# Stacked graph attention layers over batched graphs with layer normalisation

A Trainium2 kernel in raw Bass, and a series of changes to it. Each change is traced through the code, then its result is given.

The kernel runs additive attention, then `column_attention`, then `multi_head_attention`, over `nb` batches of `n` nodes. The slices of `psT` up to `2 * HALF` and of `work2` up to `2048 + n` within 3072 columns fix `n` at 1024, so a batch has eight tiles of 128 rows. Each phase is a set of per-engine programs: sync loads adjacency, GpSimd builds masks, the tensor engine transposes and multiplies, the vector engine finds masked maxima and normalises, and the scalar engine applies exponentials. In `column_attention` and `multi_head_attention`, `pipeline` issues each stage a fixed number of steps behind the first. Buffers rotate over a few slots, and counting semaphores order every reuse.

## The inputs

The reference program's inputs, by name, type and shape:

~~~text
x: float32 [8, 1024, 64]
adj: int32 [8, 1024, 1024]
L0_gnn_W1: float32 [64, 128]
L0_gnn_W2: float32 [64]
L1_gnn_U2: float32 [64, 64]
L1_gnn_W2: float32 [64, 64]
L1_gnn_yita: float32 [64, 1]
L1_gnn_beta: float32 [1, 1]
L1_gnn_linW: float32 [64, 64]
L1_gnn_linb: float32 [64]
L2_gnn_W1: float32 [64, 64]
L2_gnn_b1: float32 [64]
L2_gnn_a1: float32 [64]
L2_gnn_ba1: float32 [1]
L2_gnn_a2: float32 [64]
L2_gnn_ba2: float32 [1]
L3_gnn_Wq: float32 [64, 512]
L3_gnn_bq: float32 [512]
L3_gnn_Wk: float32 [64, 512]
L3_gnn_bk: float32 [512]
L3_gnn_Wv: float32 [64, 512]
L3_gnn_bv: float32 [512]
L3_gnn_edge_bias: float32 [5, 8]
L3_gnn_Wp: float32 [512, 64]
L3_gnn_bp: float32 [64]
~~~

## The kernel

This version passes the check below. Parts that the changes do not touch are left out, as marked.

~~~python
import numpy as np
from contextlib import ExitStack
import concourse.bass as bass
from concourse import mybir
F32 = mybir.dt.float32
BF16 = mybir.dt.bfloat16
I32 = mybir.dt.int32
ALU = mybir.AluOpType
ACT = mybir.ActivationFunctionType
P = 128
C = 64
HALF = 512
NEG = -1.0e30
LOWEST = -3.0e38
EPS = 1e-5
GAT_SLOPE = 0.2
L2_SLOPE = 0.01
GROUPS = 16
SLOTS = 4
def act_share(g):
    return (3,) if g % 2 == 0 else (2, 3)
ACT_PER_TILE = sum(len(act_share(g)) for g in range(GROUPS))
DVE_PER_TILE = 4 * GROUPS - ACT_PER_TILE
# ... lines 24 to 27 left out
def project_nodes(nc, src, dst, lin, w_a, w_b, w_t, X, B2, A2, TB, work, ident, nb, n):
# ... lines 29 to 31 left out
    with ExitStack() as ctx:
        sem = lambda s: ctx.enter_context(nc.semaphore(s))
        pX = ctx.enter_context(nc.psum_tensor(f"{lin}pX", [C, n], F32))
        pB = ctx.enter_context(nc.psum_tensor(f"{lin}pB", [P, n], F32))
        pA = ctx.enter_context(nc.psum_tensor(f"{lin}pA", [P, n // 2], F32))
        pT = ctx.enter_context(nc.psum_tensor(f"{lin}pT", [P, n], F32))
# ... lines 38 to 42 left out
        def _(act):
            for signal in (staged, b_out, t_out,):
                act.sem_inc(signal, 1)
            with act.Fori(0, nb) as b:
                act.wait_ge(transposed, b + 1)
                act.activation(xs, X[:, bass.ds(b * tiles * C, tiles * C)], ACT.Copy).then_inc(staged, 1)
                act.wait_ge(b_made, b + 2)
                act.activation(B2[:, bass.ds(b * n, n)], pB[:, :], ACT.Copy).then_inc(b_out, 1)
                if w_t is not None:
                    act.wait_ge(t_made, b + 2)
                    act.activation(TB[:, bass.ds(b * n, n)], pT[:, :], ACT.Copy).then_inc(t_out, 1)
        @block.vector
        def _(dve):
            for signal in (xT_ready, a_out,):
                dve.sem_inc(signal, 1)
            with dve.Fori(0, nb) as b:
                dve.wait_ge(transposed, b + 2)
                dve.wait_ge(a_made, b + 1)
                dve.tensor_copy(xT, pX[:, :]).then_inc(xT_ready, 1)
                dve.wait_ge(a_made, b + 2)
                dve.tensor_copy(A2[:, bass.ds(b * (n // 2), n // 2)], pA[:, :]).then_inc(a_out, 1)
# ... lines 64 to 91 left out
def additive_attention(nc, name, adj, X, XN, B2, A2, TB, w_sel, hidden, adj_in, mask, Z, PT, small, ident,
                       lin, nb, n):
    tiles = n // P
    T = nb * tiles
    rows = n // 2
    with ExitStack() as ctx:
        sem = lambda s: ctx.enter_context(nc.semaphore(name + s))
        psS = [ctx.enter_context(nc.psum_tensor(f"{name}psS{i}", [P, n], F32)) for i in range(2)]
        psT = ctx.enter_context(nc.psum_tensor(f"{name}psT", [P, n], F32))
        psO = ctx.enter_context(nc.psum_tensor(f"{name}psO", [P, HALF], F32))
        psU = ctx.enter_context(nc.psum_tensor(f"{name}psU", [P, HALF], F32))
# ... lines 103 to 116 left out
        def xt(k):
            return X[:, bass.ds(k * C, C)]
        block = ctx.enter_context(nc.Block())
        @block.sync
        def _(sp):
            def load(k, slot):
                sp.dma_start(adj_in[:, slot, :], adj[bass.ds(k * P, P), :]).then_inc(adj_loaded[slot], 16)
            load(0, 0)
            load(1, 1)
            with sp.Fori(1, T // 2) as m:
                for slot in range(2):
                    sp.wait_ge(mask_raw, 2 * m + slot - 1)
                    load(2 * m + slot, slot)
        @block.gpsimd
        def _(gp):
            def make_mask(k, m, slot, first):
# ... lines 133 to 136 left out
                gp.tensor_scalar(mask[:, slot, :], adj_in[:, slot, :], 0.0, NEG,
                                 ALU.is_le, ALU.mult).then_inc(mask_raw, 1)
                if TB is not None:
                    gp.wait_ge(mask_raw, k + 1)
                    gp.tensor_tensor(mask[:, slot, :], mask[:, slot, :],
                                     TB[:, bass.ds((k // tiles) * n, n)], ALU.add).then_inc(mask_ready, 1)
            def inverse_deviation(k):
                gp.wait_ge(var_ready, k + 1)
                gp.nop(nofuse=True)
                gp.tensor_scalar(vare, mv[:, 1:2], EPS, 1.0, ALU.add, ALU.mult).then_inc(eps_added, 1)
                gp.wait_ge(eps_added, k + 1)
                gp.tensor_tensor(rstd, vare, halfc, ALU.pow).then_inc(rstd_ready, 1)
# ... lines 149 to 157 left out
        def _(act):
            def hidden_units(k, first):
                made = 0
                for g in range(GROUPS):
                    for q in act_share(g):
                        if not (first and g < SLOTS) and q == act_share(g)[0]:
                            act.wait_ge(hid_used, k * GROUPS + g - SLOTS + 1)
                        pair = (k // tiles) * rows + (k % tiles) * (P // 2) + GROUPS * q + g
                        act.activation(hidden[:, g % SLOTS, q, :], B2[:, bass.ds((k // tiles) * n, n)], ACT.Relu,
                                       bias=A2[:, bass.ds(pair, 1)]).then_inc(hid_act, 1)
                        made += 1
                    yield g
            def exponentials(k):
                act.wait_ge(max_ready, k + 1)
                act.activation(Z[:, :], Z[:, :], ACT.Exp, bias=negm, accum_out=den).then_inc(probs_ready, 1)
            def copy_turned(k):
                act.wait_ge(probs_turned, k + 1)
                act.wait_ge(agg_ready, k)
                act.activation(PT[:, 0:HALF], psT[:, 0:HALF], ACT.Copy).then_inc(turned_act, 1)
            def copy_u(k):
                act.wait_ge(u_turned, k + 1)
                act.activation(uT, psU[0:C, 0:P], ACT.Copy).then_inc(uT_ready, 1)
            posts = {5: exponentials, 8: copy_turned}
            if lin is not None:
                posts[13] = copy_u
            def tile(k, first, post):
                for g in hidden_units(k, first):
                    if post and g in posts:
                        posts[g](k - 1)
            tile(0, True, False)
            tile(1, False, True)
            with act.Fori(1, T // 2) as m:
                for slot in range(2):
                    tile(2 * m + slot, False, True)
            for g in sorted(posts):
                posts[g](T - 1)
        @block.vector
        def _(dve):
            steps = 3 if lin is None else 7
            def hidden_units(k, first):
                for g in range(GROUPS):
                    if not (first and g < SLOTS):
                        dve.wait_ge(hid_used, k * GROUPS + g - SLOTS + 1)
                    for q in range(4):
# ... lines 202 to 204 left out
                        dve.tensor_scalar(hidden[:, g % SLOTS, q, :], B2[:, bass.ds((k // tiles) * n, n)],
                                          A2[:, bass.ds(pair, 1)], 0.0, ALU.add, ALU.max).then_inc(hid_dve, 1)
                    yield g
            def masked_max(k, par):
                dve.wait_ge(hid_used, (k + 1) * GROUPS)
                dve.wait_ge(mask_ready, k + 1)
                dve.wait_ge(probs_turned, k)
                dve.nop(nofuse=True)
                dve.tensor_tensor_reduce(out=Z[:, :], in0=psS[par][:, :], in1=mask[:, par, :], scale=1.0,
                                         scalar=LOWEST, op0=ALU.add, op1=ALU.max, accum_out=mx).then_inc(mask_used, 1)
                dve.wait_ge(mask_used, k + 1)
                dve.wait_ge(probs_ready, k)
                dve.tensor_scalar(negm, mx, -1.0, None, ALU.mult).then_inc(max_ready, 1)
            def copy_turned(k, par):
                dve.wait_ge(probs_turned, k + 1)
                dve.tensor_copy(PT[:, HALF:n], psT[:, HALF:n]).then_inc(turned_dve, 1)
            def step(k, i, ins):
                ins.then_inc(dve_step, 1)
                dve.wait_ge(dve_step, k * steps + i + 1)
            def norm_in(k, i):
                step(k, i, dve.bn_stats(stats, y))
                dve.nop(nofuse=True)
                dve.bn_aggr(mv, stats).then_inc(var_ready, 1)
            def layer_norm(k, par):
                dve.wait_ge(rstd_ready, k + 1)
                dve.tensor_scalar(XN[:, bass.ds(k * C, C)], y, mv[:, 0:1], rstd,
                                  ALU.subtract, ALU.mult).then_inc(x_written, 1)
            def weighted_plain(k, par):
                dve.wait_ge(agg_ready, k + 1)
                dve.wait_ge(x_written, k)
# ... lines 235 to 237 left out
                norm_in(k, 2)
            def weighted_lin(k, par):
                dve.wait_ge(agg_ready, k + 1)
                step(k, 0, dve.reciprocal(rden, den))
# ... lines 242 to 244 left out
                dve.scalar_tensor_tensor(out=agg, in0=xt(k), scalar=lin["beta1"], in1=agg,
                                         op0=ALU.mult, op1=ALU.add).then_inc(u_ready, 1)
            def after_lin(k, par):
                dve.wait_ge(lin_ready, k + 1)
                dve.wait_ge(x_written, k)
                step(k, 3, dve.tensor_tensor(y, psU[:, P:P + C], lin["bias"], ALU.add))
                step(k, 4, dve.scalar_tensor_tensor(out=y, in0=y, scalar=GAT_SLOPE, in1=y,
                                                    op0=ALU.mult, op1=ALU.max))
                step(k, 5, dve.tensor_tensor(y, y, xt(k), ALU.add))
                norm_in(k, 6)
            if lin is None:
                posts = {3: masked_max, 8: copy_turned, 12: weighted_plain, 14: layer_norm}
            else:
                posts = {3: masked_max, 8: copy_turned, 11: weighted_lin, 14: after_lin, 15: layer_norm}
            def tile(k, first, post, par):
                for g in hidden_units(k, first):
                    if post and g in posts:
                        posts[g](k - 1, 1 - par)
            tile(0, True, False, 0)
            tile(1, False, True, 1)
            with dve.Fori(1, T // 2) as m:
                for slot in range(2):
                    tile(2 * m + slot, False, True, slot)
# ... lines 268 to 270 left out
        def _(pe):
# ... lines 272 to 297 left out
            if lin is not None:
                posts[9] = turn_u
                posts[11] = linear
            def tile(k, par, first, post):
                if not first:
                    pe.wait_ge(mask_used, k - 1)
# ... lines 304 to 322 left out
HEADS = 8
PAIRS = HEADS // 2
EDGE_TYPES = 5
def multi_head_attention(nc, adj, out, w, X, buf, ident, nb, n):
    tiles = n // P
    STEPS = tiles * HEADS
    BODY = 2 * HEADS
    UNITS = STEPS // 2
    K, V, Q, xs, xT = buf["K"], buf["V"], buf["Q"], buf["xs"], buf["xT"]
    adj_in, maskf, biased, Z, PT = buf["adj_in"], buf["maskf"], buf["biased"], buf["Z"], buf["PT"]
    rinv, R, OT, y, yn = buf["rinv"], buf["R"], buf["OT"], buf["y"], buf["yn"]
    small = buf["small"]
    mx = lambda k: small[:, 16 + k % 8:17 + k % 8]
    negm = lambda k: small[:, 24 + k % 8:25 + k % 8]
    den = lambda k: small[:, 32 + k % 8:33 + k % 8]
    low = lambda k: small[:, 40 + k % 8:41 + k % 8]
    mv, vare, rstd, halfc, stats = small[:, 4:6], small[:, 6:7], small[:, 7:8], small[:, 8:9], small[:, 10:16]
    with ExitStack() as ctx:
        sem = lambda s: ctx.enter_context(nc.semaphore("m3" + s))
        psS = [ctx.enter_context(nc.psum_tensor(f"m3S{i}", [P, n], F32)) for i in range(2)]
        psT = ctx.enter_context(nc.psum_tensor("m3T", [P, n], F32))
        psO = ctx.enter_context(nc.psum_tensor("m3O", [P, HALF], F32))
        psQ = ctx.enter_context(nc.psum_tensor("m3Q", [P, PAIRS, P], F32))
        psR, psY = psQ[:, 0, :], psQ[:, 1, 0:C]
        staged, x_turned, xT_ready, k_made, k_out, v_made, v_out = (
# ... lines 348 to 359 left out
        def pipeline(eng, stages):
            deepest = max(lag for lag, _, _, _ in stages)
            bodies = STEPS // BODY
            def at(d, s, first, tail):
                for lag, every, phase, what in stages:
                    i = s - lag
                    if tail and i >= 0:
                        continue
                    if i >= 0:
                        dd, ss = d, i
                    elif first:
                        continue
                    else:
                        dd, ss = d - 1, i + BODY
                    if every == 1 or ss % every == phase:
                        what(dd, ss)
            for s in range(BODY):
                at(0, s, True, False)
            with eng.Fori(1, bodies) as d:
                for s in range(BODY):
                    at(d, s, False, False)
            for s in range(deepest):
                at(bodies, s, False, True)
# ... lines 383 to 387 left out
        def _(sp):
            for signal in (stored[0], stored[1]):
                sp.sem_inc(signal, 1)
            with sp.Fori(0, nb) as b:
                def load(d, s):
                    t = s // HEADS
                    sp.wait_ge(bias_ready, before(b, STEPS, d, BODY, s, HEADS))
                    sp.dma_start(adj_in[:, t, :], adj[bass.ds((b * tiles + d * 2 + t) * P, P), :]
                                 ).then_inc(adj_loaded[t], 16)
                def store(d, s):
                    t = s // HEADS
                    sp.wait_ge(y_ready, before(b, tiles, d, 2, t + 1, 0))
                    sp.dma_start(out[bass.ds((b * tiles + d * 2 + t) * P, P), :], yn[:, t, :]).then_inc(stored[t], 16)
                pipeline(sp, [(0, HEADS, 0, load), (13, HEADS, HEADS - 1, store)])
            for t in range(2):
                sp.wait_ge(stored[t], 16 * nb * tiles // 2 + 1)
        @block.gpsimd
        def _(gp):
            for signal in (mask_ready, bias_ready, eps_added, rstd_ready):
                gp.sem_inc(signal, 1)
            with gp.Fori(0, nb) as b:
                def make_mask(d, s):
                    t = s // HEADS
                    gp.wait_ge(adj_loaded[t], b * (8 * tiles) + d * 16 + 16)
                    gp.wait_ge(bias_ready, before(b, STEPS, d, BODY, s, 0))
                    gp.nop(nofuse=True)
                    gp.tensor_scalar(maskf[:, :], adj_in[:, t, :], 0.0, NEG, ALU.is_le, ALU.mult).then_inc(mask_ready, 1)
                    gp.wait_ge(mask_ready, before(b, tiles, d, 2, t + 1, 0))
                def add_bias(d, s):
                    gp.wait_ge(max_ready, before(b, STEPS, d, BODY, s, 1))
                    gp.nop(nofuse=True)
                    h = s % HEADS
                    gp.tensor_scalar(biased[:, s % 2, :], maskf[:, :], w["edge8"][:, h:h + 1], 1.0,
                                     ALU.add, ALU.mult).then_inc(bias_ready, 1)
                def inverse_deviation(d, s):
                    k = before(b, tiles, d, 2, s // HEADS + 1, 0)
                    gp.wait_ge(var_ready, k)
                    gp.nop(nofuse=True)
                    gp.tensor_scalar(vare, mv[:, 1:2], EPS, 1.0, ALU.add, ALU.mult).then_inc(eps_added, 1)
                    gp.wait_ge(eps_added, k)
                    gp.tensor_tensor(rstd, vare, halfc, ALU.pow).then_inc(rstd_ready, 1)
                pipeline(gp, [(0, HEADS, 0, make_mask), (0, 1, 0, add_bias), (12, HEADS, HEADS - 1, inverse_deviation)])
# ... lines 430 to 518 left out
        def _(act):
            for signal in (staged, k_out, probs_ready, copied, r_ready):
                act.sem_inc(signal, 1)
            with act.Fori(0, nb) as b:
                act.wait_ge(x_turned, b + 1)
                act.activation(xs, X[:, bass.ds(b * tiles * C, tiles * C)], ACT.Copy).then_inc(staged, 1)
                for h in range(PAIRS):
                    act.wait_ge(k_made, b * PAIRS + h + 2)
                    act.activation(K[:, h, :], psS[h % 2][:, :], ACT.Identity, bias=w["bk"][:, h:h + 1]).then_inc(k_out, 1)
                def exponentials(d, s):
                    act.wait_ge(leaky_ready, before(b, STEPS, d, BODY, s + 1, 0))
                    act.wait_ge(inverted, before(b, UNITS, d, BODY // 2, s // 2, 3))
                    act.activation(Z[:, s % 4, :], Z[:, s % 4, :], ACT.Exp, bias=negm(s),
                                   accum_out=den(s)).then_inc(probs_ready, 1)
                def copy_turned(d, s):
                    act.wait_ge(turned, before(b, STEPS, d, BODY, s + 1, 0))
                    act.wait_ge(weighed, before(b, UNITS, d, BODY // 2, s // 2, 1))
                    act.activation(PT[:, s % 4, :], psT[:, :], ACT.Copy).then_inc(copied, 1)
                def copy_norm(d, s):
                    u = s // 2
                    act.wait_ge(normed, before(b, UNITS, d, BODY // 2, u + 1, 0))
                    act.wait_ge(o_ready, before(b, UNITS, d, BODY // 2, u, 0))
                    act.activation(R, psR, ACT.Copy).then_inc(r_ready, 1)
                pipeline(act, [(6, 2, 1, copy_norm), (2, 1, 0, exponentials), (3, 1, 0, copy_turned)])
        @block.vector
        def _(dve):
            for signal in (xT_ready, v_out, q_ready, max_ready, low_ready, leaky_ready, inverted, inv_ready, o_ready, y_step, var_ready, y_ready):
                dve.sem_inc(signal, 1)
            with dve.Fori(0, nb) as b:
                dve.wait_ge(x_turned, b + 2)
                dve.tensor_copy(xT, psT[0:C, :]).then_inc(xT_ready, 1)
                for j in range(tiles):
                    dve.wait_ge(v_made, b * tiles + j + 2)
                    dve.tensor_tensor(V[:, j, :], psT[:, (j % 2) * HALF:(j % 2 + 1) * HALF], w["bv"],
                                      ALU.add).then_inc(v_out, 1)
                def copy_queries(d, s):
                    t = s // HEADS
                    dve.wait_ge(q_made, before(b, tiles, d, 2, t + 1, 0))
                    dve.wait_ge(scored, before(b, STEPS, d, BODY, s, HEADS))
                    dve.tensor_tensor(Q[:, t, :, :], psQ[:, :, :], w["bq"].to_broadcast([P, PAIRS, P]),
                                      ALU.add).then_inc(q_ready, 1)
                def masked_leaky(d, s):
                    k1 = before(b, STEPS, d, BODY, s + 1, 0)
# ... lines 562 to 565 left out
                    dve.tensor_tensor_reduce(out=Z[:, s % 4, :], in0=psS[s % 2][:, :], in1=biased[:, s % 2, :],
                                             scale=w["scale"], scalar=LOWEST, op0=ALU.add, op1=ALU.max,
                                             accum_out=mx(s)).then_inc(max_ready, 1)
                    dve.wait_ge(max_ready, k1)
                    dve.tensor_scalar(low(s), mx(s), -GAT_SLOPE, None, ALU.mult).then_inc(low_ready, 1)
                    dve.wait_ge(low_ready, k1)
                    dve.scalar_tensor_tensor(out=negm(s), in0=mx(s), scalar=-1.0, in1=low(s),
                                             op0=ALU.mult, op1=ALU.min)
                    dve.scalar_tensor_tensor(out=Z[:, s % 4, :], in0=Z[:, s % 4, :], scalar=GAT_SLOPE,
                                             in1=Z[:, s % 4, :], op0=ALU.mult, op1=ALU.max).then_inc(leaky_ready, 1)
                def invert(d, s):
                    u = s // 2
                    dve.wait_ge(probs_ready, before(b, STEPS, d, BODY, s + 1, 0))
                    dve.wait_ge(normed, before(b, UNITS, d, BODY // 2, u, 1))
                    at = 32 + (s - 1) % 8
                    dve.reciprocal(buf["rd"][:, u % 2, :], small[:, at:at + 2]).then_inc(inverted, 1)
                    dve.wait_ge(inverted, before(b, UNITS, d, BODY // 2, u + 1, 0))
                    dve.tensor_copy(rinv[:, u % 2, :].rearrange("p (e c) -> p e c", c=C),
                                    buf["rd"][:, u % 2, :].rearrange("p (e o) -> p e o", o=1).to_broadcast([P, 2, C])
                                    ).then_inc(inv_ready, 1)
                def normalise(d, s):
# ... lines 587 to 589 left out
                    dve.wait_ge(projected, before(b, tiles, d, 2, t, 1))
                    dve.tensor_tensor(OT[:, t, h, :], psO[:, 0:P], R, ALU.mult).then_inc(o_ready, 1)
                def norm_in(d, s):
                    t = s // HEADS
                    y1 = before(b, 3 * tiles, d, 6, 3 * t + 1, 0)
                    dve.wait_ge(projected, before(b, tiles, d, 2, t + 1, 0))
                    dve.tensor_tensor(y, psY, w["bp"], ALU.add).then_inc(y_step, 1)
                    dve.wait_ge(y_step, y1)
                    dve.tensor_tensor(y, y, X[:, bass.ds((b * tiles + d * 2 + t) * C, C)], ALU.add).then_inc(y_step, 1)
                    dve.wait_ge(y_step, y1 + 1)
                    dve.bn_stats(stats, y).then_inc(y_step, 1)
# ... lines 601 to 603 left out
                def norm_out(d, s):
                    t = s // HEADS
                    dve.wait_ge(rstd_ready, before(b, tiles, d, 2, t + 1, 0))
                    dve.wait_ge(stored[t], b * (8 * tiles) + d * 16 + 1)
                    dve.tensor_scalar(yn[:, t, :], y, mv[:, 0:1], rstd, ALU.subtract, ALU.mult).then_inc(y_ready, 1)
                pipeline(dve, [(7, 2, 1, normalise), (0, HEADS, 0, copy_queries), (11, HEADS, HEADS - 1, norm_in),
                               (13, HEADS, HEADS - 1, norm_out), (5, 2, 1, invert), (1, 1, 0, masked_leaky)])
def load_constants(nc, ins, loads, zeros, ident, identb, small):
    with ExitStack() as ctx:
        sem = lambda s: ctx.enter_context(nc.semaphore(s))
# ... lines 614 to 616 left out
        def _(sp):
            sp.wait_ge(zeroed, len(zeros))
            for dst, src in loads:
                sp.dma_start(dst, src).then_inc(loaded, 16)
            sp.wait_ge(loaded, 16 * len(loads))
        @block.vector
        def _(dve):
            for z in zeros:
                dve.memset(z, 0.0).then_inc(zeroed, 1)
        @block.gpsimd
        def _(gp):
            gp.memset(ident, 0.0).then_inc(made, 1)
            gp.memset(identb, 0.0).then_inc(made, 1)
            gp.wait_ge(made, 2)
            gp.affine_select(out=ident, in_=ident, compare_op=ALU.not_equal, fill=1.0, base=0,
                             pattern=[[-1, P]], channel_multiplier=1)
            gp.affine_select(out=identb, in_=identb, compare_op=ALU.not_equal, fill=1.0, base=0,
                             pattern=[[-1, P]], channel_multiplier=1)
            gp.memset(small[:, 8:9], -0.5)
def build(nc, a, out, nb, n, stages=4):
    tiles = n // P
    adj = a["adj"]
    with ExitStack() as ctx:
        sb = lambda name, shape, dt=F32: ctx.enter_context(nc.sbuf_tensor(name, shape, dt))
        X = [sb("x_even", [P, nb * tiles * C]), sb("x_odd", [P, nb * tiles * C])]
        ident, identb, small = sb("ident", [P, P]), sb("identb", [P, P], BF16), sb("small", [P, 320])
        with ExitStack() as gat:
            sg = lambda name, shape, dt=F32: gat.enter_context(nc.sbuf_tensor(name, shape, dt))
            B2, A2 = sg("B2", [P, nb * n]), sg("A2", [P, nb * n // 2])
            TB = sg("TB", [P, nb * n])
            hidden = sg("hidden", [P, SLOTS, 4, n])
            adj_in, mask = sg("adj_in", [P, 2, n], I32), sg("mask", [P, 2, n])
            Z, PT = sg("Z", [P, n]), sg("PT", [P, n])
# ... lines 650 to 673 left out
        if stages == 2:
            store_rows(nc, X[0], out, nb * tiles)
            return
        with ExitStack() as l2:
            sg = lambda name, shape, dt=F32: l2.enter_context(nc.sbuf_tensor(name, shape, dt))
            F2 = sg("F2", [P, n])
            F2B, F1, SEQ = sg("F2B", [P, nb * n]), sg("F1", [P, nb * tiles]), sg("SEQ", [P, nb * tiles * C])
            RET, work = sg("RET", [C, nb * n]), sg("work2", [P, 3072])
            adj_in, maskb = sg("adj_in2", [P, 2, n], I32), sg("maskb", [P, 2, n], BF16)
            U, Y = sg("U", [P, 2, n]), sg("Y", [P, 4, n])
            w1, b1col, b1row, a1 = sg("w1", [C, C]), sg("b1col", [C, 1]), sg("b1row", [P, 1, C]), sg("a1", [C, 1])
            a2 = sg("a2", [C, 1])
            a2B, ba1, ba2 = sg("a2B", [C, P]), sg("ba1", [P, 1]), sg("ba2", [P, 1])
            w = dict(W1=w1[:, :], b1col=b1col[:, :], b1row=b1row[:, :, :], a1=a1[:, :], a2B=a2B[:, :],
                     ba1=ba1[:, :], ba2=ba2[:, :])
            load_weights(nc, "w2", [(w1[:, :], a["L2_gnn_W1"]), (b1col[:, :], a["L2_b1col"]),
                              (b1row[:, 0, :], a["L2_b1row"].to_broadcast([P, C])), (a1[:, :], a["L2_a1col"]),
                              (a2[:, :], a["L2_a2col"]),
                              (ba1[:, :], a["L2_ba1"].to_broadcast([P, 1])),
# ... lines 693 to 700 left out
        with ExitStack() as l3:
            sg = lambda name, shape, dt=F32: l3.enter_context(nc.sbuf_tensor(name, shape, dt))
            buf = dict(K=sg("K", [P, PAIRS, n]), V=sg("V", [P, tiles, HEADS * C]), Q=sg("Q", [P, 2, PAIRS, P]),
                       xs=sg("xs", [P, tiles * C])[:, :], xT=sg("xT", [C, n])[:, :],
                       adj_in=sg("adj_in3", [P, 2, n], I32), maskf=sg("maskf", [P, n]), biased=sg("biased", [P, 2, n]),
                       Z=sg("Z3", [P, 4, n]), PT=sg("PT3", [P, 4, n]), rd=sg("rd", [P, 2, 2]),
# ... lines 707 to 722 left out
def load_weights(nc, name, loads, spread=()):
    with ExitStack() as ctx:
        loaded = ctx.enter_context(nc.semaphore(name + "_loaded"))
        block = ctx.enter_context(nc.Block())
        @block.sync
        def _(sp):
            for dst, src in loads:
                sp.dma_start(dst, src).then_inc(loaded, 16)
            sp.wait_ge(loaded, 16 * len(loads))
        @block.vector
        def _(dve):
            dve.wait_ge(loaded, 16 * len(loads))
            for dst, src in spread:
                dve.tensor_copy(dst, src)
# ... lines 737 to 740 left out
        def _(dve):
            dve.tensor_scalar(edge8[:, :, :], edge8[:, :, :], float(C) ** 0.5, None, ALU.mult)
def layer1_constants(nc, loads, w_sel, w_t, ycol, beta):
    with ExitStack() as ctx:
        loaded, scaled = ctx.enter_context(nc.semaphore("w1_loaded")), ctx.enter_context(nc.semaphore("w1_scaled"))
        block = ctx.enter_context(nc.Block())
        @block.sync
        def _(sp):
            for dst, src in loads:
                sp.dma_start(dst, src).then_inc(loaded, 16)
            sp.wait_ge(loaded, 16 * len(loads))
        @block.vector
        def _(dve):
            dve.tensor_scalar(w_sel[:, :], w_sel[:, :], 1.0 - GAT_SLOPE, None, ALU.mult)
            dve.memset(w_t[:, :], GAT_SLOPE).then_inc(scaled, 1)
            dve.wait_ge(scaled, 1)
            dve.tensor_scalar(w_t[:, :], w_t[:, :], ycol[:, :], None, ALU.mult)
            dve.tensor_scalar(beta[:, :], beta[:, :], 1.0, None, ALU.add)
def store_rows(nc, X, out, tiles):
    with ExitStack() as ctx:
        stored = ctx.enter_context(nc.semaphore("stored"))
        block = ctx.enter_context(nc.Block())
        @block.sync
        def _(sp):
            sp.dma_start(out.rearrange("(t p) c -> p t c", p=P),
                         X[:, :].rearrange("p (t c) -> p t c", c=C)).then_inc(stored, 16)
            sp.wait_ge(stored, 16)
# ... lines 768 to 789 left out
def project_layer2(nc, w, X, F2B, F1, SEQ, work, ident, nb, n):
    tiles = n // P
    xs, xT, seqT = work[:, 0:tiles * C], work[0:C, 1024:1024 + n], work[0:C, 2048:2048 + n]
    with ExitStack() as ctx:
        sem = lambda s: ctx.enter_context(nc.semaphore("p2" + s))
        pX = ctx.enter_context(nc.psum_tensor("p2X", [C, n], F32))
        pT = ctx.enter_context(nc.psum_tensor("p2T", [C, n], F32))
        pF = ctx.enter_context(nc.psum_tensor("p2F", [P, n], F32))
        pS = ctx.enter_context(nc.psum_tensor("p2S", [P, tiles * C], F32))
        p1 = ctx.enter_context(nc.psum_tensor("p21", [P, HALF], F32))
# ... lines 800 to 804 left out
        def _(act):
            for signal in (staged, seqT_out, f2_out,):
                act.sem_inc(signal, 1)
            with act.Fori(0, nb) as b:
                act.wait_ge(transposed, b + 1)
                act.activation(xs, X[:, bass.ds(b * tiles * C, tiles * C)], ACT.Copy).then_inc(staged, 1)
                act.wait_ge(seqT_made, b + 2)
                act.wait_ge(f_made, b + 1)
                act.activation(seqT, pT[:, :], ACT.Identity, bias=w["b1col"]).then_inc(seqT_out, 1)
                act.wait_ge(f_made, b + 2)
                act.activation(F2B[:, bass.ds(b * n, n)], pF[:, :], ACT.Identity, bias=w["ba2"]).then_inc(f2_out, 1)
        @block.vector
        def _(dve):
            for signal in (xT_ready, seq_out, f1_out,):
                dve.sem_inc(signal, 1)
            with dve.Fori(0, nb) as b:
                dve.wait_ge(transposed, b + 2)
                dve.wait_ge(seq_made, b + 1)
                dve.tensor_copy(xT, pX[:, :]).then_inc(xT_ready, 1)
                dve.wait_ge(seq_made, b + 2)
                dve.tensor_tensor(SEQ[:, bass.ds(b * tiles * C, tiles * C)].rearrange("p (t c) -> p t c", c=C),
                                  pS[:, :].rearrange("p (t c) -> p t c", c=C),
                                  w["b1row"].to_broadcast([P, tiles, C]), ALU.add).then_inc(seq_out, 1)
                dve.wait_ge(f_made, b + 2)
                dve.tensor_scalar(F1[:, bass.ds(b * tiles, tiles)], p1[:, 0:tiles], w["ba1"], None,
                                  ALU.add).then_inc(f1_out, 1)
        @block.tensor
        def _(pe):
# ... lines 833 to 862 left out
def column_attention(nc, adj, F2B, F2, F1, SEQ, RET, adj_in, maskb, U, Y, small, identb, nb, n):
    tiles = n // P
    T = nb * tiles
    with ExitStack() as ctx:
        sem = lambda s: ctx.enter_context(nc.semaphore("c2" + s))
        pM = [ctx.enter_context(nc.psum_tensor(f"c2M{i}", [P, n], BF16)) for i in range(2)]
        pR = ctx.enter_context(nc.psum_tensor("c2R", [C, n], F32))
        adj_loaded = [sem(f"adj_loaded{i}") for i in range(2)]
        mask_ready, mask_turned, max_ready, shifted = (
            sem("mask_ready"), sem("mask_turned"), sem("max_ready"), sem("shifted"))
        leaky_ready, probs_ready, seq_scaled, summed, ret_out = (
            sem("leaky_ready"), sem("probs_ready"), sem("seq_scaled"), sem("summed"), sem("ret_out"))
        mask_binary = sem("mask_binary")
        dve_step, inverted, f2_ready = sem("dve_step"), sem("inverted"), sem("f2_ready")
        col = lambda i, par: small[:, 16 + 2 * i + par:17 + 2 * i + par]
        scaled = [small[:, 64:128], small[:, 128:192]]
        block = ctx.enter_context(nc.Block())
        def pipeline(eng, stages):
            deepest = max(lag for lag, _ in stages)
            def at(b, j, first):
                for lag, what in stages:
                    if j >= lag:
                        what(b, j - lag, first and j == lag)
                    elif not first:
                        what(b - 1, j - lag + tiles, False)
            for j in range(tiles):
                at(0, j, True)
            if nb > 1:
                with eng.Fori(1, nb) as b:
                    for j in range(tiles):
                        at(b, j, False)
            for j in range(deepest):
                for lag, what in stages:
                    if j < lag:
                        what(nb - 1, j - lag + tiles, False)
        @block.sync
        def _(sp):
            def load(b, j, first):
                if not (isinstance(b, int) and b == 0 and j < 2):
                    sp.wait_ge(mask_ready, b * tiles + j - 1)
                sp.dma_start(adj_in[:, j % 2, :].rearrange("p (t c) -> p t c", c=P),
                             adj[bass.ds(b * n, n), j * P:(j + 1) * P].rearrange("(t p) c -> p t c", p=P)
                             ).then_inc(adj_loaded[j % 2], 16)
            pipeline(sp, [(0, load)])
        @block.gpsimd
        def _(gp):
            def make_mask(b, j, first):
                gp.wait_ge(adj_loaded[j % 2], 16 * (b * (tiles // 2) + j // 2 + 1))
                if not (isinstance(b, int) and b == 0 and j < 2):
                    gp.wait_ge(mask_turned, b * tiles + j - 1)
                gp.nop(nofuse=True)
                gp.tensor_scalar(maskb[:, j % 2, :], adj_in[:, j % 2, :], 1.0, 0.0,
                                 ALU.min, ALU.max).then_inc(mask_binary, 1)
                gp.wait_ge(mask_binary, b * tiles + j + 1)
                gp.nop(nofuse=True)
                gp.tensor_scalar(maskb[:, j % 2, :], maskb[:, j % 2, :], -NEG, NEG,
                                 ALU.mult, ALU.add).then_inc(mask_ready, 1)
            pipeline(gp, [(0, make_mask)])
        @block.tensor
        def _(pe):
            def turn(b, j, first):
                pe.wait_ge(mask_ready, b * tiles + j + 1)
                if not (isinstance(b, int) and b == 0 and j < 2):
                    pe.wait_ge(max_ready, b * tiles + j - 1)
                pe.nop(nofuse=True)
                for t in range(tiles):
                    last = pe.transpose(pM[j % 2][:, t * P:(t + 1) * P], maskb[:, j % 2, t * P:(t + 1) * P], identb)
                last.then_inc(mask_turned, 1)
            def weigh(b, j, first):
                pe.wait_ge(seq_scaled, b * tiles + j + 1)
                if j == 0:
                    pe.wait_ge(ret_out, b)
                for h in range(n // HALF):
                    last = pe.matmul(pR[:, h * HALF:(h + 1) * HALF], scaled[j % 2],
                                     Y[:, j % 4, h * HALF:(h + 1) * HALF], start=j == 0, stop=j == tiles - 1)
                last.then_inc(summed, 1)
            pipeline(pe, [(0, turn), (2, weigh)])
        @block.vector
        def _(dve):
            def masked_max(b, j, first):
                k, par = b * tiles + j, j % 2
                if j == 0:
                    dve.wait_ge(f2_ready, b + 1)
                dve.wait_ge(mask_turned, k + 1)
# ... lines 947 to 950 left out
                dve.tensor_tensor_reduce(out=U[:, par, :], in0=pM[par][:, :], in1=F2[:, :],
                                         scale=1.0, scalar=LOWEST, op0=ALU.add, op1=ALU.max,
                                         accum_out=col(0, par)).then_inc(max_ready, 1)
                dve.wait_ge(max_ready, k + 1)
                dve.tensor_tensor(col(1, par), col(0, par), F1[:, bass.ds(k, 1)], ALU.add).then_inc(dve_step, 1)
                dve.wait_ge(dve_step, dve_count(b, j, 0))
                dve.tensor_scalar(col(2, par), col(1, par), -L2_SLOPE, None, ALU.mult).then_inc(dve_step, 1)
                dve.wait_ge(dve_step, dve_count(b, j, 1))
                dve.scalar_tensor_tensor(out=col(3, par), in0=col(1, par), scalar=-1.0, in1=col(2, par),
                                         op0=ALU.mult, op1=ALU.min)
            def dve_count(b, j, i):
                return 2 * (b * tiles + j) + i + 1
            def leaky(b, j, first):
                k, par = b * tiles + j, j % 2
                dve.wait_ge(shifted, k + 1)
                dve.scalar_tensor_tensor(out=Y[:, j % 4, :], in0=Y[:, j % 4, :], scalar=L2_SLOPE, in1=Y[:, j % 4, :],
                                         op0=ALU.mult, op1=ALU.max).then_inc(leaky_ready, 1)
            def scale_seq(b, j, first):
                k, par = b * tiles + j, j % 2
                dve.wait_ge(probs_ready, k + 1)
                if not (isinstance(b, int) and b == 0 and j < 2):
                    dve.wait_ge(summed, k - 1)
                dve.reciprocal(col(5, par), col(4, par)).then_inc(inverted, 1)
                dve.wait_ge(inverted, k + 1)
                dve.tensor_scalar(scaled[par], SEQ[:, bass.ds(k * C, C)], col(5, par), None,
                                  ALU.mult).then_inc(seq_scaled, 1)
            pipeline(dve, [(0, masked_max), (1, leaky), (2, scale_seq)])
        @block.scalar
        def _(act):
            def shift(b, j, first):
                k, par = b * tiles + j, j % 2
                act.wait_ge(max_ready, k + 1)
                if not (isinstance(b, int) and b == 0 and j < 4):
                    act.wait_ge(summed, k - 3)
                act.activation(Y[:, j % 4, :], U[:, par, :], ACT.Identity,
                               bias=F1[:, bass.ds(k, 1)]).then_inc(shifted, 1)
            def exponentials(b, j, first):
                k, par = b * tiles + j, j % 2
                act.wait_ge(leaky_ready, k + 1)
                act.activation(Y[:, j % 4, :], Y[:, j % 4, :], ACT.Exp, bias=col(3, par),
                               accum_out=col(4, par)).then_inc(probs_ready, 1)
            def batch_f2(b, j, first):
                if j == 0:
                    act.wait_ge(max_ready, b * tiles)
                    act.activation(F2[:, :], F2B[:, bass.ds(b * n, n)], ACT.Copy).then_inc(f2_ready, 1)
            def evict(b, j, first):
                if j == tiles - 1:
                    act.wait_ge(summed, b * tiles + tiles)
                    act.activation(RET[:, bass.ds(b * n, n)], pR[:, :], ACT.Copy).then_inc(ret_out, 1)
            pipeline(act, [(0, batch_f2), (0, shift), (1, exponentials), (2, evict)])
def finish_layer2(nc, RET, X, XN, work, small, ident, nb, n):
# ... lines 1002 to 1006 left out
    with ExitStack() as ctx:
        sem = lambda s: ctx.enter_context(nc.semaphore("f2" + s))
        pE = ctx.enter_context(nc.psum_tensor("f2E", [P, tiles * C], F32))
# ... lines 1010 to 1014 left out
        def _(act):
            with act.Fori(0, nb) as b:
                act.wait_ge(neg_ready, b + 1)
                act.activation(neg, neg, ACT.Exp).then_inc(exp_ready, 1)
        @block.tensor
        def _(pe):
            with pe.Fori(0, nb) as b:
                pe.wait_ge(elu_ready, b + 1)
                pe.nop(nofuse=True)
                for t in range(tiles):
                    last = pe.transpose(pE[:, t * C:(t + 1) * C], neg[:, t * P:(t + 1) * P], ident[0:C, 0:C])
                last.then_inc(turned, 1)
        @block.gpsimd
        def _(gp):
            with gp.Fori(0, nb) as b:
                gp.wait_ge(var_ready, b + 1)
                gp.nop(nofuse=True)
                gp.tensor_scalar(vare, mv[:, :, 1], EPS, 1.0, ALU.add, ALU.mult).then_inc(eps_added, 1)
                gp.wait_ge(eps_added, b + 1)
                gp.tensor_tensor(rstd, vare, halfc, ALU.pow).then_inc(rstd_ready, 1)
        @block.vector
        def _(dve):
            with dve.Fori(0, nb) as b:
                ret = RET[:, bass.ds(b * n, n)]
                dve.tensor_scalar(neg, ret, 0.0, None, ALU.min).then_inc(neg_ready, 1)
                dve.wait_ge(exp_ready, b + 1)
                dve.scalar_tensor_tensor(out=neg, in0=ret, scalar=0.0, in1=neg, op0=ALU.max,
                                         op1=ALU.add).then_inc(elu_ready, 1)
                dve.wait_ge(turned, b + 1)
                dve.scalar_tensor_tensor(out=y, in0=pE[:, :], scalar=-1.0, in1=X[:, bass.ds(b * tiles * C, tiles * C)],
                                         op0=ALU.add, op1=ALU.add).then_inc(y_ready, 1)
                dve.wait_ge(y_ready, b + 1)
                for t in range(tiles):
                    last = dve.bn_stats(stats[:, t, :], y[:, t * C:(t + 1) * C])
                last.then_inc(stats_ready, 1)
                dve.wait_ge(stats_ready, b + 1)
                dve.nop(nofuse=True)
                for t in range(tiles):
                    last = dve.bn_aggr(mv[:, t, :], stats[:, t, :])
                last.then_inc(var_ready, 1)
                dve.wait_ge(rstd_ready, b + 1)
                for t in range(tiles):
                    last = dve.tensor_scalar(XN[:, bass.ds((b * tiles + t) * C, C)], y[:, t * C:(t + 1) * C],
                                             mv[:, t, 0:1], rstd[:, t:t + 1], ALU.subtract, ALU.mult)
                last.then_inc(written, 1)
def kernel(**inputs):
# ... lines 1061 to 1065 left out
    args = {name: nc.dram_tensor(name, v.shape, mybir.dt.from_np(v.dtype), kind="ExternalInput").ap()
            for name, v in arrays.items()}
    out = nc.dram_tensor("out", (nb * n, C), F32, kind="ExternalOutput").ap()
# ... lines 1069 to 1072 left out
~~~

## The check

Each version is built for the chip and then run in the instruction-level simulator with its race detector on. The run must end, and the outputs must be finite and agree with the reference within bounds. A version can fail by a data race (a PSUM bank conflict among them), a semaphore race, a deadlock, NaN or inf, wrong values, a read of memory that it has not written, or a refusal by the build. The simulator fills memory that was never written with NaN and refuses most reads of bytes that still belong to an earlier tile.

## Change 1, to the kernel above

~~~diff
--- before.py
+++ after.py
@@ -680,7 +680,7 @@
             F2B, F1, SEQ = sg("F2B", [P, nb * n]), sg("F1", [P, nb * tiles]), sg("SEQ", [P, nb * tiles * C])
             RET, work = sg("RET", [C, nb * n]), sg("work2", [P, 3072])
             adj_in, maskb = sg("adj_in2", [P, 2, n], I32), sg("maskb", [P, 2, n], BF16)
-            U, Y = sg("U", [P, 2, n]), sg("Y", [P, 4, n])
+            U, Y = sg("U", [P, 2, n]), sg("Y", [P, 2, n])
             w1, b1col, b1row, a1 = sg("w1", [C, C]), sg("b1col", [C, 1]), sg("b1row", [P, 1, C]), sg("a1", [C, 1])
             a2 = sg("a2", [C, 1])
             a2B, ba1, ba2 = sg("a2B", [C, P]), sg("ba1", [P, 1]), sg("ba2", [P, 1])
@@ -872,7 +872,6 @@
             sem("mask_ready"), sem("mask_turned"), sem("max_ready"), sem("shifted"))
         leaky_ready, probs_ready, seq_scaled, summed, ret_out = (
             sem("leaky_ready"), sem("probs_ready"), sem("seq_scaled"), sem("summed"), sem("ret_out"))
-        mask_binary = sem("mask_binary")
         dve_step, inverted, f2_ready = sem("dve_step"), sem("inverted"), sem("f2_ready")
         col = lambda i, par: small[:, 16 + 2 * i + par:17 + 2 * i + par]
         scaled = [small[:, 64:128], small[:, 128:192]]
@@ -911,12 +910,8 @@
                 if not (isinstance(b, int) and b == 0 and j < 2):
                     gp.wait_ge(mask_turned, b * tiles + j - 1)
                 gp.nop(nofuse=True)
-                gp.tensor_scalar(maskb[:, j % 2, :], adj_in[:, j % 2, :], 1.0, 0.0,
-                                 ALU.min, ALU.max).then_inc(mask_binary, 1)
-                gp.wait_ge(mask_binary, b * tiles + j + 1)
-                gp.nop(nofuse=True)
-                gp.tensor_scalar(maskb[:, j % 2, :], maskb[:, j % 2, :], -NEG, NEG,
-                                 ALU.mult, ALU.add).then_inc(mask_ready, 1)
+                gp.tensor_scalar(maskb[:, j % 2, :], adj_in[:, j % 2, :], 0.0, NEG,
+                                 ALU.is_le, ALU.mult).then_inc(mask_ready, 1)
             pipeline(gp, [(0, make_mask)])
         @block.tensor
         def _(pe):
@@ -934,7 +929,7 @@
                     pe.wait_ge(ret_out, b)
                 for h in range(n // HALF):
                     last = pe.matmul(pR[:, h * HALF:(h + 1) * HALF], scaled[j % 2],
-                                     Y[:, j % 4, h * HALF:(h + 1) * HALF], start=j == 0, stop=j == tiles - 1)
+                                     Y[:, j % 2, h * HALF:(h + 1) * HALF], start=j == 0, stop=j == tiles - 1)
                 last.then_inc(summed, 1)
             pipeline(pe, [(0, turn), (2, weigh)])
         @block.vector
@@ -963,7 +958,7 @@
             def leaky(b, j, first):
                 k, par = b * tiles + j, j % 2
                 dve.wait_ge(shifted, k + 1)
-                dve.scalar_tensor_tensor(out=Y[:, j % 4, :], in0=Y[:, j % 4, :], scalar=L2_SLOPE, in1=Y[:, j % 4, :],
+                dve.scalar_tensor_tensor(out=Y[:, par, :], in0=Y[:, par, :], scalar=L2_SLOPE, in1=Y[:, par, :],
                                          op0=ALU.mult, op1=ALU.max).then_inc(leaky_ready, 1)
             def scale_seq(b, j, first):
                 k, par = b * tiles + j, j % 2
@@ -980,14 +975,14 @@
             def shift(b, j, first):
                 k, par = b * tiles + j, j % 2
                 act.wait_ge(max_ready, k + 1)
-                if not (isinstance(b, int) and b == 0 and j < 4):
-                    act.wait_ge(summed, k - 3)
-                act.activation(Y[:, j % 4, :], U[:, par, :], ACT.Identity,
+                if not (isinstance(b, int) and b == 0 and j < 2):
+                    act.wait_ge(summed, k - 1)
+                act.activation(Y[:, par, :], U[:, par, :], ACT.Identity,
                                bias=F1[:, bass.ds(k, 1)]).then_inc(shifted, 1)
             def exponentials(b, j, first):
                 k, par = b * tiles + j, j % 2
                 act.wait_ge(leaky_ready, k + 1)
-                act.activation(Y[:, j % 4, :], Y[:, j % 4, :], ACT.Exp, bias=col(3, par),
+                act.activation(Y[:, par, :], Y[:, par, :], ACT.Exp, bias=col(3, par),
                                accum_out=col(4, par)).then_inc(probs_ready, 1)
             def batch_f2(b, j, first):
                 if j == 0:
~~~

The change shrinks `Y` to two slots addressed by `j % 2`, makes `shift` wait for `summed` at `k - 1`, and builds `maskb` with one `tensor_scalar`, dropping `mask_binary`. Two things are to be checked: whether `shift`'s wait on `summed` frees its `Y` slot without closing a cycle of waits, and whether the single `make_mask` instruction gives 0 on edges and `NEG` elsewhere.

`shift` of step k fills `Y[:, par, :]`. `leaky` and `exponentials` rewrite it in place behind `shifted` and `leaky_ready` at `k + 1`, and `weigh` reads `Y[:, j % 2, ...]` behind `seq_scaled`, which `scale_seq` raises after `probs_ready` at `k + 1`. With eight tiles the parity alternates across batches too, so the slot's next writer is `shift` of step k+2. Its wait asks for k+1 increments of `summed`, so `weigh` of step k has completed.

When `shift` of step k reaches that wait, `max_ready` at `k + 1` has passed, so the reduction in `masked_max` and the `turn` of step k are done. The vector engine still needs `shift` of k-1, `exponentials` of k-2 and an older `summed`. All precede on their queues, and so does the `evict` behind `ret_out`. `weigh` of k-2 therefore runs, and no circle closes.

In `make_mask`, `ALU.is_le` gives 1 for a non-edge, and `ALU.mult` makes it `NEG`. An edge gives 0 times `NEG`, a negative zero that adds nothing. `mask_ready` rises once per tile, as `turn` counts it.

Verdict: it passes the check.

Result: the version passed the check.

## Change 2, to the kernel above

~~~diff
--- before.py
+++ after.py
@@ -934,7 +934,7 @@
                     pe.wait_ge(ret_out, b)
                 for h in range(n // HALF):
                     last = pe.matmul(pR[:, h * HALF:(h + 1) * HALF], scaled[j % 2],
-                                     Y[:, j % 4, h * HALF:(h + 1) * HALF], start=j == 0, stop=j == tiles - 1)
+                                     Y[:, j % 2, h * HALF:(h + 1) * HALF], start=j == 0, stop=j == tiles - 1)
                 last.then_inc(summed, 1)
             pipeline(pe, [(0, turn), (2, weigh)])
         @block.vector
~~~

The change makes `weigh` take its moving operand from `Y[:, j % 2, ...]`, while `shift`, `leaky` and `exponentials` keep indexing `Y` by `j % 4`. Two things are to be checked: whether `weigh` reads, for every `j`, the slot that `exponentials` filled for that `j`, and whether `shift`'s wait on `summed` at `k - 3` covers every slot that `weigh` reads.

`exponentials` leaves step j's weights in `Y[:, j % 4, :]`, and `weigh` now reads `Y[:, j % 2, ...]`. For j = 0 and j = 1 the two indices agree. For j = 2 the weights lie in slot 2 while `weigh` reads slot 0, which belongs to steps 0 and 4.

`shift` waits for `summed` at `k - 3`, which proves `weigh` of step k-4 complete and nothing newer. `shift` of step 4 writes slot 0 behind `max_ready` at 5 and `summed` at 1, so `weigh` of step 2 is not known to be done. `weigh` of step 2 waits for `seq_scaled` at 3. The vector engine raises that in `scale_seq` of step 2, after `masked_max` of step 4 and `leaky` of step 3, and that `leaky` waits only for `shift` of step 3.

So once `masked_max` of step 4 completes, the scalar engine's write of slot 0 and the tensor engine's read of it have no semaphore between them: a race on `Y`. The operand is also the wrong step's, but values are compared only after the run ends.

Verdict: it fails with a data race.

Result: the version failed with a data race.

~~~text
RaceCondition: Single-core race (core 0)
READ(Y) without proper synchronization with prior op WRITE(Y) which is Activation instruction #3465, but this READ is only synchronized with Activation instructions through #3464.
Prior Instruction I-6877 : ACT Activation wait:S[c2summed]>=1 out=[dt.float32@Y_set:[[4096, 128], [1, 1024]]] in=[dt.float32@U_set:[[2048, 128], [1, 1024]], dt.float32@F1_set+4:[[64, 128], [1, 1]], 1, 0] func=ActivationFunctionType.Identity  update:S[c2shifted]++1
Current Instruction I-6204 :  PE Matmult wait:S[c2seq_scaled]>=3 out=[dt.float32@c2R_set:[[1024, 64], [1, 512]]] in=[dt.float32@Y_set:[[4096, 128], [1, 512]], dt.float32@small_set+64:[[320, 128], [1, 64]]] start_tensor_calc=False stop_tensor_calc=False tile_size=(128, 64) tile_position=(0, 0) 
~~~

## Change 3, on top of change 1

~~~diff
--- before.py
+++ after.py
@@ -680,7 +680,7 @@
             F2B, F1, SEQ = sg("F2B", [P, nb * n]), sg("F1", [P, nb * tiles]), sg("SEQ", [P, nb * tiles * C])
             RET, work = sg("RET", [C, nb * n]), sg("work2", [P, 3072])
             adj_in, maskb = sg("adj_in2", [P, 2, n], I32), sg("maskb", [P, 2, n], BF16)
-            U, Y = sg("U", [P, 2, n]), sg("Y", [P, 2, n])
+            U, Y = sg("U", [P, 2, n]), sg("Y", [P, 4, n])
             w1, b1col, b1row, a1 = sg("w1", [C, C]), sg("b1col", [C, 1]), sg("b1row", [P, 1, C]), sg("a1", [C, 1])
             a2 = sg("a2", [C, 1])
             a2B, ba1, ba2 = sg("a2B", [C, P]), sg("ba1", [P, 1]), sg("ba2", [P, 1])
@@ -872,6 +872,7 @@
             sem("mask_ready"), sem("mask_turned"), sem("max_ready"), sem("shifted"))
         leaky_ready, probs_ready, seq_scaled, summed, ret_out = (
             sem("leaky_ready"), sem("probs_ready"), sem("seq_scaled"), sem("summed"), sem("ret_out"))
+        mask_binary = sem("mask_binary")
         dve_step, inverted, f2_ready = sem("dve_step"), sem("inverted"), sem("f2_ready")
         col = lambda i, par: small[:, 16 + 2 * i + par:17 + 2 * i + par]
         scaled = [small[:, 64:128], small[:, 128:192]]
@@ -910,8 +911,12 @@
                 if not (isinstance(b, int) and b == 0 and j < 2):
                     gp.wait_ge(mask_turned, b * tiles + j - 1)
                 gp.nop(nofuse=True)
-                gp.tensor_scalar(maskb[:, j % 2, :], adj_in[:, j % 2, :], 0.0, NEG,
-                                 ALU.is_le, ALU.mult).then_inc(mask_ready, 1)
+                gp.tensor_scalar(maskb[:, j % 2, :], adj_in[:, j % 2, :], 1.0, 0.0,
+                                 ALU.min, ALU.max).then_inc(mask_binary, 1)
+                gp.wait_ge(mask_binary, b * tiles + j + 1)
+                gp.nop(nofuse=True)
+                gp.tensor_scalar(maskb[:, j % 2, :], maskb[:, j % 2, :], -NEG, NEG,
+                                 ALU.mult, ALU.add).then_inc(mask_ready, 1)
             pipeline(gp, [(0, make_mask)])
         @block.tensor
         def _(pe):
~~~

The change allocates `Y` with four slots again and restores the two-instruction `make_mask` with `mask_binary`, keeping `Y` indexed by `j % 2`. Two things are to be checked: whether `shift`, `leaky`, `exponentials` and `weigh` agree on a slot that `summed` at `k - 1` protects, and whether the wait on `mask_binary` orders the in-place second write of `maskb` after the first.

`shift`, `leaky` and `exponentials` index `Y` by `par`, which is `j % 2`, and `weigh` by `j % 2` itself, so all four name slot 0 or 1. Slots 2 and 3 of the larger tensor are neither written nor read. A slot's chain is `shifted`, `leaky_ready`, `probs_ready`, `seq_scaled`, each at k+1. Its next writer, `shift` of step k+2, waits for `summed` at k+1, which counts `weigh` of steps 0 to k.

The first `tensor_scalar` writes 0 or 1, exact in bf16, and raises `mask_binary` once per tile. The second reads and rewrites the same `maskb` slot behind `gp.wait_ge(mask_binary, b * tiles + j + 1)`, a count reached only when this tile's first write is complete. The Trainium skill's "GPSIMD Engine Reference" says that consecutive Pool instructions are no barrier between the cores, and that a wait on the completion semaphore is.

The second write turns 1 into 0 and 0 into `NEG`, then raises `mask_ready`. `turn` and the reload of `adj_in` count `mask_ready`, so both follow the finished mask.

Verdict: it passes the check.

Result: the version passed the check.
